# A change to a kernel

A Trainium2 kernel in raw Bass. Each change is traced through the code before it is run; then its result is given, and at the end why.

## The inputs

From the reference program:

~~~python
kernel_name = 'mk_sandwich_d1_jaxref_r4_687e42'
~~~

The reference program's inputs, by name, type and shape:

~~~text
L0_attn_x: float32 [8, 512, 256]
L0_attn_W_in: float32 [1088, 256]
L0_attn_dw_weight: float32 [512, 4]
L0_attn_dw_bias: float32 [512]
L0_attn_W_bc: float32 [4096, 512]
L0_attn_W_out: float32 [256, 512]
L0_attn_skip: float32 [512]
L0_attn_A_log: float32 [32, 32]
L0_attn_dt_bias: float32 [32]
L0_ffn_W1: float32 [1024, 256]
L0_ffn_b1: float32 [1024]
L0_ffn_W2: float32 [256, 1024]
L0_ffn_b2: float32 [256]
~~~

## The kernel

This version passes the check below. Parts that the changes do not touch are left out, as marked.

~~~python
from contextlib import ExitStack
import concourse.bass as bass
from concourse import mybir
F32 = mybir.dt.float32
ALU = mybir.AluOpType
ACT = mybir.ActivationFunctionType
AX = mybir.AxisListType
P = 128
B, T, D = 8, 512, 256
TT = T // P
KD = D // P
DI = 512
KI = DI // P
H, N, DH = 32, 32, 16
HP = P // N
HG = H // HP
NJ = 4
# ... lines 18 to 24 stand in the diff
EXP_CAP = 2e4
TINY = 1e-12
class Signal:
    def __init__(self, ctx, nc, name, per, step=1, credited=True):
        self.sem, self.per, self.step = ctx.enter_context(nc.semaphore(name)), per, step
        self.given = per if credited else 0
    def at(self, b, item):
        return (b * self.per + self.given + item + 1) * self.step
class Own:
    def __init__(self, sem):
        self.sem, self.n = sem, 0
    def one(self):
        self.n += 1
        return 1
# ... lines 39 to 42 left out
def project(nc, a, dram):
    with ExitStack() as ctx:
        def sb(name, shape):
            return ctx.enter_context(nc.sbuf_tensor(name, shape, F32))
        def sem(name):
            return ctx.enter_context(nc.semaphore(name))
        ident = sb("p_ident", [P, P])
# ... lines 50 to 62 left out
        conv = sb("conv", [P, KI, T])
        val = sb("val", [P, KI, T])
        gate = sb("gate", [P, KI, T])
# ... lines 66 to 76 stand in the diff
        ps_w = [ctx.enter_context(nc.psum_tensor(f"ps_w{k}", [P, T], F32)) for k in range(BANKS)]
        ps_l = ctx.enter_context(nc.psum_tensor("ps_l", [P, T], F32))
# ... lines 79 to 84 stand in the diff
        xn_ready = sig("xn_ready", TT)
        var_ready = sig("var_ready", 1)
        sd_ready = sig("sd_ready", 1)
# ... lines 88 to 109 left out
        with nc.Block() as block:
            @block.sync
            def _(sp):
                for dst, src in ((ident, a["ident"]), (taps, a["taps"]), (dw_bias, a["dw_bias"]),
                                 (skip, a["skip"]), (dt_bias, a["dt_bias"])):
                    sp.dma_start(dst.ap(), src).then_inc(consts_in, 16)
                sp.dma_start(w_in.ap(), a["w_inT"].rearrange("(k p) o -> p k o", p=P)).then_inc(consts_in, 16)
                for s in (compact_in, steps_stored, val_stored, gate_stored, svg_stored, u_stored):
                    sp.sem_inc(s.sem, s.given * s.step)
                with sp.Fori(0, B) as b:
                    sp.wait_ge(logit_ready.sem, logit_ready.at(b, 0))
                    for n in range(2):
                        sp.dma_start(compact[:, n, :], logits[n * H:(n + 1) * H, :].rearrange("h (c t) -> h c t", c=TT)
                                     ).then_inc(compact_in.sem, compact_in.step)
                    sp.wait_ge(gate_ready.sem, gate_ready.at(b, KI - 1))
                    sp.dma_start(dram["gateT"][b], gate.ap()).then_inc(gate_stored.sem, gate_stored.step)
                    sp.wait_ge(val_ready.sem, val_ready.at(b, KI - 1))
                    sp.dma_start(dram["valT"][b], val.ap()).then_inc(val_stored.sem, val_stored.step)
                    sp.wait_ge(steps_ready.sem, steps_ready.at(b, 0))
                    for name, src in (("n_alpha", n_alpha.ap()), ("beta", beta.ap()), ("dt", dt.ap()),
# ... lines 130 to 136 stand in the diff
                    sp.wait_ge(u_ready.sem, u_ready.at(b, TT - 1))
                    sp.dma_start(dram["u"][b], u.ap()).then_inc(u_stored.sem, u_stored.step)
                for s in (steps_stored, val_stored, gate_stored, svg_stored, u_stored):
                    sp.wait_ge(s.sem, s.at(B - 1, s.per - 1))
            @block.gpsimd
            def _(pool):
                with pool.Fori(0, B) as b:
# ... lines 144 to 146 left out
            def _(pe):
                for s in (xT_made, logit_made, tile_made, u_made):
                    pe.sem_inc(s.sem, s.given * s.step)
                pe.wait_ge(consts_in, 96)
                def transpose_xn(b):
                    pe.wait_ge(xn_ready.sem, xn_ready.at(b, TT - 1))
                    pe.wait_ge(xnT_ready.sem, xnT_ready.at(b, -1))
                    for k in range(KD):
                        for t in range(TT):
                            mm = pe.transpose(ps_x[k][:, t * P:(t + 1) * P], xn[:, t, k * P:(k + 1) * P], ident.ap())
                    mm.then_inc(xT_made.sem, xT_made.step)
                def tile(b, i):
# ... lines 159 to 164 left out
                    col = (DI + i * P) if i < KI else (i - KI) * P
                    for k in range(KD):
                        mm = pe.matmul(ps_w[i % BANKS].ap(), w_in[:, k, col:col + P], xnT[:, k, :],
                                       start=(k == 0), stop=(k == KD - 1))
                    mm.then_inc(tile_made.sem, tile_made.step)
                def body(b, last):
                    pe.wait_ge(xnT_ready.sem, xnT_ready.at(b, KD - 1))
                    pe.wait_ge(logit_ready.sem, logit_ready.at(b, -1))
                    for k in range(KD):
                        mm = pe.matmul(ps_l[0:2 * H, :], w_in[:, k, 2 * DI:2 * DI + 2 * H], xnT[:, k, :],
# ... lines 175 to 181 left out
                    for t in range(TT):
                        pe.wait_ge(val_ready.sem, val_ready.at(b, KI - 1))
                        pe.wait_ge(u_ready.sem, u_ready.at(b, t - 2))
                        for k in range(KI):
                            mm = pe.transpose(ps_u[t % 2][:, k * P:(k + 1) * P], val[:, k, t * P:(t + 1) * P], ident.ap())
# ... lines 187 to 239 left out
            def _(dve):
# ... lines 241 to 285 left out
                def step_sizes(b):
                    dve.wait_ge(one_ez_ready.sem, one_ez_ready.at(b, 0))
                    dve.wait_ge(steps_stored.sem, steps_stored.at(b, -1))
                    dve.tensor_scalar(kd.ap(), w.ap(), 1.0, TINY, ALU.subtract, ALU.max).then_inc(own.sem, own.one())
                    dve.wait_ge(own.sem, own.n)
                    dve.reciprocal(dt.ap(), kd.ap()).then_inc(own.sem, own.one())
                    dve.wait_ge(own.sem, own.n)
                    dve.tensor_tensor(dt.ap(), dt.ap(), ez.ap(), ALU.mult).then_inc(own.sem, own.one())
                    dve.wait_ge(exps_ready.sem, exps_ready.at(b, 2))
                    dve.tensor_scalar(kd.ap(), ek.ap(), 1.0, 1.0 / K_MAX, ALU.add, ALU.mult).then_inc(own.sem, own.one())
                    dve.wait_ge(own.sem, own.n)
                    dve.tensor_tensor(dt.ap(), dt.ap(), lz.ap(), ALU.mult).then_inc(own.sem, own.one())
                    dve.reciprocal(kd.ap(), kd.ap()).then_inc(own.sem, own.one())
                    dve.wait_ge(own.sem, own.n)
                    dve.tensor_scalar(dt.ap(), dt.ap(), DT_MIN, DT_MAX, ALU.max, ALU.min).then_inc(own.sem, own.one())
                    dve.wait_ge(own.sem, own.n)
                    dve.tensor_tensor(kd.ap(), kd.ap(), dt.ap(), ALU.mult).then_inc(own.sem, own.one())
# ... lines 303 to 315 stand in the diff
                    if not last:
                        layernorm(b + 1)
                    dve.wait_ge(val_ready.sem, val_ready.at(b, -1))
# ... lines 319 to 324 left out
                    for i in range(KI):
                        dve.wait_ge(val_ready.sem, val_ready.at(b, i))
                        dve.scalar_tensor_tensor(out=svg[:, i, :], in0=val[:, i, :], scalar=skip[:, i:i + 1],
                                                 in1=gate[:, i, :], op0=ALU.mult, op1=ALU.mult).then_inc(svg_ready.sem, svg_ready.step)
# ... lines 329 to 335 left out
                over_rows(dve, body)
def mix(nc, a, dram):
# ... lines 338 to 346 stand in the diff
        def ps(name):
            return ctx.enter_context(nc.psum_tensor("m_ps_" + name, [P, T], F32))
        def sem(name):
            return ctx.enter_context(nc.semaphore("m_" + name))
        def sig(name, per, step=1, credited=True):
            return Signal(ctx, nc, "m_" + name, per, step, credited)
# ... lines 353 to 367 stand in the diff
        raw = [sb(f"raw{s}", [P, NJ, T]) for s in range(2)]
        sq = sb("sq", [P, 2, T])
        scale = sb("scale", [P, NJ, T])
        rows_ = sb("rows", [P, T])
        compact = sb("compact", [P, SEG])
        factor = sb("factor", [P, SEG])
        k = [sb(f"k{s}", [P, 2, T]) for s in range(2)]
# ... lines 375 to 395 stand in the diff
        val_in = sig("val_in", 1, 16)
        u_in = [sig(f"u_in{s}", HG // 2, 16) for s in range(2)]
# ... lines 398 to 407 left out
        a_made = sig("a_made", HG * NJ)
        raw_ready = sig("raw_ready", HG * NJ)
        sq_ready = sig("sq_ready", HG * NJ)
        sums_made = sig("sums_made", HG * NJ)
# ... lines 412 to 415 left out
        scale_in = sig("scale_in", HG * HP, 16)
        scaled = sig("scaled", HG)
# ... lines 418 to 449 stand in the diff
                def heads(name, b, h, groups):
                    return dram[name][b].rearrange("(g h) t -> h g t", h=HP)[h, groups]
                def load_u(b, group):
                    heads_of_group = slice(group * HP * DH, (group + 1) * HP * DH)
                    sp.dma_start(u[:, group % 2], dram["u"][b][:, :, heads_of_group]
                                 ).then_inc(u_in[group % 2].sem, u_in[group % 2].step)
                def load_n_alpha(b, half):
                    groups = slice(half * HALF, (half + 1) * HALF)
                    for h in range(HP):
                        sp.dma_start(shear[h * N:(h + 1) * N, 1, groups, :],
                                     spread(heads("n_alpha", b, h, groups))).then_inc(n_alpha_in[half].sem, n_alpha_in[half].step)
                def load_beta(b, group):
                    for h in range(HP):
                        sp.dma_start(shear[h * N:(h + 1) * N, 0, group, :],
                                                           spread(dram["beta"][b, group * HP + h])).then_inc(beta_in[group].sem, beta_in[group].step)
                def load_e_end(b):
                    for h in range(HP):
                        sp.dma_start(e_end[h * N:(h + 1) * N, 0, :, :], spread(heads("e_end", b, h, slice(0, HG)))).then_inc(e_end_in.sem, e_end_in.step)
# ... lines 468 to 471 left out
                                     spread(dram["gd"][b, group * HP + h])).then_inc(d.sem, d.step)
# ... lines 473 to 508 left out
                def body(b, last):
                    for group in range(HG):
# ... lines 511 to 515 left out
                        if not last:
                            if group % HALF == 0:
                                sp.wait_ge(stepped.sem, stepped.at(b, group // HALF))
                                load_n_alpha(b + 1, group // HALF)
                            if group == LAST - 1:
                                sp.wait_ge(a_made.sem, a_made.at(b, HG * NJ - 1))
                                sp.dma_start(valT.ap(), dram["valT"][b + 1]).then_inc(val_in.sem, val_in.step)
                            load_beta(b + 1, group)
                        if not (last and group >= LAST - 1):
                            sp.wait_ge(coef_ready.sem, coef_ready.at(b, group))
                            load_gd(*((b, group + 2) if group < LAST - 1 else (b + 1, group + 2 - HG)))
                        if ahead:
                            sp.wait_ge(y_made.sem, y_made.at(b, group - 1))
# ... lines 529 to 531 left out
                    if not last:
                        load_e_end(b + 1)
# ... lines 534 to 540 stand in the diff
                def products(b, group, js):
                    for j in js:
# ... lines 543 to 546 left out
                        for kt in range(KI):
                            mm = pe.matmul(ps_a[j % 2].ap(), w_bc[:, j, kt, :], valT[:, kt, :],
                                           start=(kt == 0), stop=(kt == KI - 1))
                        mm.then_inc(a_made.sem, a_made.step)
                        if j:
                            sum_squares(b, group, j - 1)
                def sum_squares(b, group, j):
                    pe.wait_ge(sq_ready.sem, sq_ready.at(b, group * NJ + j))
# ... lines 555 to 607 stand in the diff
                                heads = slice(h * N, (h + 1) * N)
# ... lines 609 to 615 stand in the diff
                inner(0, 0, True)
                def body(b, last):
                    for group in range(HG):
                        more = not (last and group >= LAST - 1)
# ... lines 620 to 624 left out
                        if not (last and group == LAST):
# ... lines 626 to 628 left out
            def _(act):
# ... lines 630 to 643 left out
                def evacuate(b, group, j, loads=True):
# ... lines 645 to 647 left out
                    act.wait_ge(a_made.sem, a_made.at(b, group * NJ + j))
                    act.wait_ge(sums_made.sem, sums_made.at(b, group * NJ + j - 2))
                    act.activation(sq[:, j % 2, :], ps_a[j % 2].ap(), ACT.Square).then_inc(sq_ready.sem, sq_ready.step)
                    act.activation(raw[s][:, j, :], ps_a[j % 2].ap(), ACT.Copy).then_inc(raw_ready.sem, raw_ready.step)
# ... lines 652 to 654 left out
                def norms(b, group):
                    act.wait_ge(sums_made.sem, sums_made.at(b, group * NJ + NJ - 1))
                    act.wait_ge(compact_in.sem, compact_in.at(b, group * NJ - 1))
                    act.activation(rows_.ap(), ps_s.ap(), ACT.Sqrt).then_inc(norm_ready.sem, norm_ready.step)
                def copy_kT(b, group):
# ... lines 660 to 666 stand in the diff
                    act.activation(y.ap(), ps_y.ap(), ACT.Copy).then_inc(y_ready.sem, y_ready.step)
                    act.wait_ge(y_ready.sem, y_ready.at(b, group))
                    for h in range(HP):
                        act.dma_start(dram["yT"][b, group, h * DH:(h + 1) * DH, :],
                                      y[h * N:h * N + DH, :]).then_inc(y_stored.sem, y_stored.step)
# ... lines 672 to 721 left out
            def _(dve):
                for s in (stepped, sum_ready, rows_ready, scaled, raw_used, k_ready, q_ready, g_ready, dX_ready,
                          coef_ready, X_ready):
                    dve.sem_inc(s.sem, s.given * s.step)
                dve.memset(one.ap(), 1.0).then_inc(const_set, 1)
                dve.memset(e_end.ap(), 1.0).then_inc(const_set, 1)
                dve.memset(factor.ap(), 1.0).then_inc(const_set, 1)
                dve.memset(ps_y.ap(), 0.0).then_inc(const_set, 1)
                dve.memset(carry.ap(), 1.0).then_inc(const_set, 1)
                own = Own(own_dve)
                dve.wait_ge(const_set, 5)
                dve.memset(carry[:, :, 0:1], 0.0).then_inc(own.sem, own.one())
                for row in range(2):
                    for comp in range(2):
                        dve.memset(psi[:, row, comp, :, :, 0:1], 1.0 if row == comp else 0.0).then_inc(own.sem, own.one())
                dve.wait_ge(own.sem, own.n)
# ... lines 738 to 746 stand in the diff
                    dve.wait_ge(beta_scaled.sem, beta_scaled.at(b, half * HALF + HALF - 1))
                    dve.wait_ge(stepped.sem, stepped.at(b, half - 1))
                    dve.wait_ge(raw_used.sem, raw_used.at(b - 1, half * HALF + HALF - 1))
                    dve.wait_ge(coef_ready.sem, coef_ready.at(b - 1, half * HALF + HALF - 1))
                def step_psi(b, half, first, last):
                    for i in range(first, last):
                        t = i // 2
                        if i:
# ... lines 755 to 761 stand in the diff
                                                    prod[:, :, ::-1, :], ALU.add)
                            ins.then_inc(steps.sem, steps.one()) if t < C - 1 else ins.then_inc(stepped.sem, stepped.step)
                def step_rows(b, half, t):
                    before = steps.n
                    for row in range(2):
                        if t:
                            dve.wait_ge(steps.sem, before if row else before - 1)
                        dve.tensor_tensor(prod[:, row], psi_t[half][:, row, :, :, t], shear_t[half][:, :, :, t],
                                          ALU.mult).then_inc(steps.sem, steps.one())
                    for row in range(2):
                        dve.wait_ge(steps.sem, before + 1 + row)
                        ins = dve.tensor_tensor(psi_t[half][:, row, :, :, t + 1], psi_t[half][:, row, :, :, t],
                                                prod[:, row, ::-1, :], ALU.add)
                        ins.then_inc(steps.sem, steps.one()) if row == 0 or t < C - 1 else ins.then_inc(stepped.sem, stepped.step)
# ... lines 776 to 786 left out
                def scales(b, group, between):
                    dve.wait_ge(compact_in.sem, compact_in.at(b, (group + 1) * NJ - 1))
                    dve.tensor_scalar(compact.ap(), compact.ap(), NORM_EPS, None, ALU.add).then_inc(own.sem, own.one())
                    between(1)
                    dve.wait_ge(own.sem, own.n)
                    dve.reciprocal(compact.ap(), compact.ap()).then_inc(own.sem, own.one())
                    between(1)
                    dve.wait_ge(factor_in.sem, factor_in.at(b, 3 * (group + 1) - 1))
                    dve.wait_ge(own.sem, own.n)
                    dve.tensor_tensor(compact.ap(), compact.ap(), factor.ap(), ALU.mult).then_inc(rows_ready.sem, rows_ready.step)
                    between(1)
                start_psi(0, 0)
                for t in range(C):
                    if t == C // 2:
                        scales(0, 0, lambda n: None)
                    step_rows(0, 0, t)
                log_sum(0, 0)
                clear_counts()
                def body(b, last):
                    dve.wait_ge(e_end_in.sem, e_end_in.at(b, HP - 1))
                    for group in range(HG):
# ... lines 808 to 814 stand in the diff
                            nonlocal done
                            n = min(n, end_at - done)
                            if n and done == 0:
# ... lines 818 to 834 stand in the diff
                        b_scaled = own.n
                        advance(1)
                        dve.wait_ge(raw_ready.sem, raw_ready.at(b, group * NJ + 3))
                        dve.tensor_tensor(r4[:, 2:4, :], r4[:, 2:4, :], scale[:, 2:4, :], ALU.mult).then_inc(scaled.sem, scaled.step)
# ... lines 839 to 845 stand in the diff
                        kz_made = own.n
                        advance(1)
                        dve.tensor_tensor(by_chunk(kt), over_rows_of(r4[:, 1, :]),
                                          psi[:, :, 1, group, :, 1:], ALU.mult).then_inc(own.sem, own.one())
                        kx_made = own.n
                        advance(1)
                        dve.wait_ge(scaled.sem, scaled.at(b, group))
                        dve.wait_ge(det_ready.sem, det_ready.at(b, group))
                        dve.tensor_tensor(r4[:, 2:4, :], r4[:, 2:4, :],
                                          det[s].ap().unsqueeze(1).to_broadcast([P, 2, T]), ALU.mult).then_inc(own.sem, own.one())
                        c_scaled = own.n
                        advance(1)
                        dve.wait_ge(own.sem, kx_made)
                        dve.tensor_tensor(k[s].ap(), k[s].ap(), kt.ap(), ALU.add).then_inc(k_ready.sem, k_ready.step)
                        advance(1)
                        dve.wait_ge(own.sem, c_scaled)
                        dve.wait_ge(k_ready.sem, k_ready.at(b, group))
                        dve.tensor_tensor(by_chunk(kt), over_rows_of(r4[:, 2, :]),
                                          psi[:, :, 1, group, :, 1:], ALU.mult).then_inc(own.sem, own.one())
                        advance(1)
                        dve.tensor_tensor(by_chunk(q[s])[:, ::-1], over_rows_of(r4[:, 3, :]),
                                          psi[:, :, 0, group, :, 1:], ALU.mult).then_inc(raw_used.sem, raw_used.step)
                        cz_made = own.n
                        advance(1)
                        dve.wait_ge(own.sem, cz_made)
                        dve.wait_ge(raw_used.sem, raw_used.at(b, group))
                        dve.tensor_tensor(q[s][:, 0, :], kt[:, 1, :], q[s][:, 0, :], ALU.subtract).then_inc(own.sem, own.one())
                        advance(1)
# ... lines 874 to 910 stand in the diff
                                advance(1)
                                dve.wait_ge(own.sem, v_made)
                            into = V.ap() if c else dX[:, 0]
                            dve.tensor_tensor(cross.ap(), coef[:, :, :, c].unsqueeze(3).to_broadcast([P, 2, 2, DH]),
                                              into.unsqueeze(1).to_broadcast([P, 2, 2, DH]), ALU.mult).then_inc(own.sem, own.one())
                            cross_made = own.n
                            advance(1)
                            dve.wait_ge(own.sem, cross_made)
# ... lines 919 to 928 stand in the diff
    F32R = mybir.dt.float32r
    with ExitStack() as ctx:
        def sb(name, shape, dt=F32):
            return ctx.enter_context(nc.sbuf_tensor("f_" + name, shape, dt))
        def sem(name):
            return ctx.enter_context(nc.semaphore("f_" + name))
        def sig(name, per, step=1, credited=True):
            return Signal(ctx, nc, "f_" + name, per, step, credited)
        ident = sb("ident", [P, P])
# ... lines 938 to 949 left out
        half = sb("half", [P, 2])
# ... lines 951 to 961 left out
        on = sb("on", [P, TT, D])
# ... lines 963 to 970 left out
        ps_o = [ctx.enter_context(nc.psum_tensor(f"f_ps_o{k}", [P, 2, D], F32)) for k in range(2)]
        ps_x = [ctx.enter_context(nc.psum_tensor(f"f_ps_x{k}", [P, T], F32)) for k in range(KD)]
        ps_h = [ctx.enter_context(nc.psum_tensor(f"f_ps_h{k}", [P, T], F32)) for k in range(2)]
        ps_2 = [ctx.enter_context(nc.psum_tensor(f"f_ps_2{k}", [P, 2, D], F32)) for k in range(2)]
        consts_in = sem("consts_in")
        weights_in = sem("weights_in")
        const_set = sem("const_set")
        sums_made = sem("sums_made")
# ... lines 979 to 995 left out
        g_ready = sig("g_ready", KF)
# ... lines 997 to 1011 left out
        with nc.Block() as block:
# ... lines 1013 to 1057 left out
            def _(pe):
# ... lines 1059 to 1061 left out
                def project_out(b, s, t):
# ... lines 1063 to 1065 left out
                    for k in range(KI):
                        mm = pe.matmul(ps_o[t // 2][:, t % 2, :], y[s][:, k, t * P:(t + 1) * P], w_out[:, k, :],
# ... lines 1068 to 1070 left out
                def transpose_xn(b):
                    pe.wait_ge(xn_ready.sem, xn_ready.at(b, 0))
                    pe.wait_ge(xl_ready.sem, xl_ready.at(b, -1))
                    for k in range(KD):
                        for t in range(TT):
                            mm = pe.transpose(ps_x[k][:, t * P:(t + 1) * P], xn[:, t, k * P:(k + 1) * P], ident.ap())
# ... lines 1077 to 1086 left out
                def body(b, s, i, left):
                    pe.wait_ge(xl_ready.sem, xl_ready.at(b, KD - 1))
                    for f in range(KF):
                        pe.wait_ge(g_ready.sem, g_ready.at(b, f - 2))
                        for k in range(KD):
                            for part in (xh, xl):
                                mm = pe.matmul(ps_h[f % 2].ap(), t1[:, k, f * P:(f + 1) * P], part[:, k, :],
# ... lines 1094 to 1102 left out
                    for t in range(TT):
                        for f in range(KF):
                            for part in (gh, gl):
                                mm = pe.matmul(ps_2[t // 2][:, t % 2, :], part[:, f, t * P:(t + 1) * P], t2[:, f, :],
                                               start=(f == 0 and part is gh), stop=(f == KF - 1 and part is gl),
                                               skip_group_check=True)
# ... lines 1109 to 1162 left out
            def _(dve):
# ... lines 1164 to 1232 left out
                def body(b, s, i, left):
# ... lines 1234 to 1254 left out
                    dve.reciprocal(rstd[2].ap(), sd[2].ap()).then_inc(own.sem, own.one())
# ... lines 1256 to 1259 left out
                    dve.tensor_tensor(res.ap(), x1[s].ap(), o2.ap(), ALU.add).then_inc(res_ready.sem, res_ready.step)
# ... lines 1261 to 1263 left out
                rows(dve, body)
def build(nc, a, out):
    def scratch(name, *shape):
# ... lines 1267 to 1273 stand in the diff
    }
    project(nc, a, dram)
    mix(nc, a, dram)
    ffn(nc, a, dram, out)
_OUTS = [((B, T, D), "float32")]
def kernel(L0_attn_x, L0_attn_W_in, L0_attn_dw_weight, L0_attn_dw_bias, L0_attn_W_bc, L0_attn_W_out, L0_attn_skip,
# ... lines 1280 to 1287 left out
    steps = w_in[2 * DI:].reshape(H, 2, D)
# ... lines 1289 to 1313 left out
~~~

## The check

Each version is built for the chip and then run in the instruction-level simulator with its race detector on. The run must end, and the outputs must be finite and agree with the reference within bounds. A version can fail by a data race, a semaphore race, a deadlock, NaN or inf, wrong values, a read of memory that it has not written, or a refusal by the build. The simulator fills memory that was never written with NaN and refuses most reads of bytes that still belong to an earlier tile.

## Change 1, to the kernel above

~~~diff
--- before.py
+++ after.py
@@ -18,7 +18,9 @@
 TAPS = 4
 FF = 1024
 KF = FF // P
-C = P
+C = 64
+NC = T // C
+PAIRS = NC // 2
 LN_EPS = 1e-5
 NORM_EPS = 1e-8
 DT_MIN, DT_MAX, K_MAX = 1e-4, 0.1, 0.5
@@ -66,11 +68,12 @@
         svg = sb("svg", [P, KI, T])
         u = sb("p_u", [P, TT, DI])
         logits = sb("logits", [2 * H, T])
-        compact = sb("p_compact", [P, 2, C])
+        compact = sb("p_compact", [P, 2, P])
         ez, ek, lz, w, dt, kd, zero, e_inv, n_alpha, beta = (
-            sb(name, [P, C]) for name in ("ez", "ek", "lz", "w", "dt", "kd", "zero", "e_inv", "n_alpha", "beta"))
-        gd = sb("gd", [P, C])
-        E = sb("E", [P, C + 1])
+            sb(name, [P, P]) for name in ("ez", "ek", "lz", "w", "dt", "kd", "zero", "e_inv", "n_alpha", "beta"))
+        gd = sb("gd", [P, P])
+        E = sb("E", [P, 2, C + 1])
+        e_last = sb("e_last", [P, 2])
         eps = sb("p_eps", [P, 1])
         ps_x = [ctx.enter_context(nc.psum_tensor(f"ps_x{k}", [P, T], F32)) for k in range(KD)]
         BANKS = 3
@@ -79,6 +82,8 @@
         ps_u = [ctx.enter_context(nc.psum_tensor(f"ps_u{k}", [P, T], F32)) for k in range(2)]
         def sig(name, per, step=1, credited=True):
             return Signal(ctx, nc, "p_" + name, per, step, credited)
+        def halves(v):
+            return v.ap().rearrange("p (c t) -> p c t", c=2)
         consts_in = sem("p_consts_in")
         const_set = sem("p_const_set")
         x_in = sig("x_in", 1, 16, credited=False)
@@ -130,7 +135,7 @@
                                       ("e_inv", e_inv.ap()), ("gd", gd.ap())):
                         sp.dma_start(dram[name][b].rearrange("h (c t) -> (h c) t", c=TT), src
                                      ).then_inc(steps_stored.sem, steps_stored.step)
-                    sp.dma_start(dram["e_end"][b].rearrange("h (c o) -> (h c) o", o=1), e_inv[:, C - 1:C]
+                    sp.dma_start(dram["e_end"][b].rearrange("h (c o) -> (h c) o", o=2), e_last.ap()
                                  ).then_inc(steps_stored.sem, steps_stored.step)
                     sp.wait_ge(svg_ready.sem, svg_ready.at(b, KI - 1))
                     sp.dma_start(dram["svgT"][b], svg.ap()).then_inc(svg_stored.sem, svg_stored.step)
@@ -303,13 +308,16 @@
                     dve.wait_ge(own.sem, own.n)
                     dve.tensor_scalar(kd.ap(), kd.ap(), 1.0, None, ALU.add).then_inc(own.sem, own.one())
                     dve.wait_ge(own.sem, own.n)
-                    dve.tensor_tensor_scan(E[:, 1:], kd.ap(), zero.ap(), 1.0, ALU.mult, ALU.add).then_inc(own.sem, own.one())
-                    dve.wait_ge(own.sem, own.n)
-                    dve.reciprocal(e_inv.ap(), E[:, 1:]).then_inc(own.sem, own.one())
-                    dve.tensor_tensor(beta.ap(), dt.ap(), E[:, 0:C], ALU.mult).then_inc(own.sem, own.one())
+                    for c in range(2):
+                        dve.tensor_tensor_scan(E[:, c, 1:], halves(kd)[:, c, :], halves(zero)[:, c, :], 1.0,
+                                               ALU.mult, ALU.add).then_inc(own.sem, own.one())
+                    dve.wait_ge(own.sem, own.n)
+                    dve.reciprocal(halves(e_inv), E[:, :, 1:]).then_inc(own.sem, own.one())
+                    dve.tensor_tensor(halves(beta), halves(dt), E[:, :, 0:C], ALU.mult).then_inc(own.sem, own.one())
                     dve.wait_ge(own.sem, own.n)
                     dve.scalar_tensor_tensor(out=n_alpha.ap(), in0=dt.ap(), scalar=-1.0, in1=e_inv.ap(),
                                              op0=ALU.mult, op1=ALU.mult).then_inc(own.sem, own.one())
+                    dve.tensor_copy(e_last.ap(), halves(e_inv)[:, :, C - 1]).then_inc(own.sem, own.one())
                     dve.wait_ge(own.sem, own.n)
                     dve.tensor_tensor(gd.ap(), n_alpha.ap(), beta.ap(), ALU.mult).then_inc(steps_ready.sem, steps_ready.step)
                 def body(b, last):
@@ -338,9 +346,7 @@
     LAST = HG - 1
     HALF = HG // 2
     SEG = NJ * HP * T // P
-    STEPS = (33, 33, 33, 29)
-    MID_STEPS, LATE_STEPS = 18, 6
-    assert sum(STEPS) == C
+    STEPS = C // HALF
     with ExitStack() as ctx:
         def sb(name, shape):
             return ctx.enter_context(nc.sbuf_tensor("m_" + name, shape, F32))
@@ -353,15 +359,14 @@
         ident = sb("ident", [P, P])
         head_sum = sb("head_sum", [P, N])
         causal = sb("causal", [P, C])
-        head_block = sb("head_block", [P, HP, DH])
-        carry = sb("carry", [P, TT, C])
+        carry = sb("carry", [P, NC, C])
         A = sb("A", [P, HG])
         nA = sb("nA", [P, HG])
         one = sb("one", [P, 1])
-        psi = sb("psi", [P, 2, 2, HG, TT, C + 1])
+        psi = sb("psi", [P, 2, 2, HG, NC, C + 1])
         shear = sb("shear", [P, 2, HG, T])
-        prod = sb("prod", [P, 2, 2, HALF * TT])
-        e_end = sb("e_end", [P, 2, HG, TT])
+        prod = sb("prod", [P, 2, 2, HALF * NC])
+        e_end = sb("e_end", [P, 2, HG, NC])
         w_bc = sb("w_bc", [P, NJ, KI, P])
         valT = sb("valT", [P, KI, T])
         u = sb("u", [P, 2, TT, HP * DH])
@@ -375,21 +380,20 @@
         q = [sb(f"q{s}", [P, 2, T]) for s in range(2)]
         det = [sb(f"det{s}", [P, T]) for s in range(2)]
         kt = sb("kt", [P, 2, T])
-        g = sb("g", [P, HP, T])
-        kT = sb("kT", [P, 2, (TT - 1) * P])
-        dX = sb("dX", [P, TT - 1, 2, DH])
-        X = sb("X", [P, TT - 1, 2, DH])
+        g = sb("g", [P, HP, PAIRS * C])
+        kT = sb("kT", [P, 2, T])
+        dX = sb("dX", [P, NC - 1, 2, DH])
+        X = sb("X", [P, NC - 1, 2, DH])
         cross = sb("cross", [P, 2, 2, DH])
         V = sb("V", [P, 2, DH])
-        end = sb("end", [P, 2, TT])
-        coef = sb("coef", [P, 2, 2, TT])
+        end = sb("end", [P, 2, NC])
+        coef = sb("coef", [P, 2, 2, NC])
         y = sb("y", [P, T])
         ps_a = [ps(f"a{n}") for n in range(2)]
         ps_s = ps("s")
-        ps_g = [ps(f"g{n}") for n in range(HP)]
+        ps_g = ctx.enter_context(nc.psum_tensor("m_ps_g", [P, HP, T], F32))
         ps_y = ps("y")
-        KW = (TT - 1) * P
-        ps_dX = ps_y[:, 0:(TT - 1) * 2 * DH]
+        ps_dX = ps_y[:, 0:(NC - 1) * 2 * DH]
         consts_in = sem("consts_in")
         const_set = sem("const_set")
         w_in = [sig(f"w_in{j}", HG, 16) for j in range(NJ)]
@@ -418,32 +422,37 @@
         raw_used = sig("raw_used", HG)
         k_ready = sig("k_ready", HG)
         q_ready = sig("q_ready", HG)
-        g_made = sig("g_made", HG * HP)
-        g_ready = sig("g_ready", HG * HP)
+        g_made = sig("g_made", HG)
+        g_ready = sig("g_ready", HG * 2)
         kT_made = sig("kT_made", HG * 2)
         kT_ready = sig("kT_ready", HG * 2)
         dX_made = sig("dX_made", HG)
         dX_ready = sig("dX_ready", HG)
+        passed = sem("passed")
+        even_states = sig("even_states", HG)
+        even_outputs = sig("even_outputs", HG)
         coef_ready = sig("coef_ready", HG)
-        X_ready = sig("X_ready", HG * (TT - 1))
+        X_ready = sig("X_ready", HG * (NC - 1))
         y_made = sig("y_made", HG)
         y_ready = sig("y_ready", HG)
         y_stored = sig("y_stored", HG * HP, 16)
         steps_dve, own_dve = sem("steps_dve"), sem("own_dve")
         def chunks(v):
-            return v.rearrange("p (c t) -> p c t", c=TT)
+            return v.rearrange("p (c t) -> p c t", c=NC)
         def by_chunk(v):
-            return v.ap().rearrange("p r (c t) -> p r c t", c=TT)
+            return v.ap().rearrange("p r (c t) -> p r c t", c=NC)
         def over_rows_of(v):
-            return chunks(v).unsqueeze(1).to_broadcast([P, 2, TT, C])
+            return chunks(v).unsqueeze(1).to_broadcast([P, 2, NC, C])
         def spread(src, parts=N):
             return src.unsqueeze(0).to_broadcast([parts, *src.shape])
         with nc.Block() as block:
             @block.sync
             def _(sp):
-                for dst, name in ((ident, "ident"), (head_sum, "head_sum"), (causal, "causal"), (A, "a_log")):
+                for dst, name in ((ident, "ident"), (head_sum, "head_sum"), (A, "a_log")):
                     sp.dma_start(dst.ap(), a[name]).then_inc(consts_in, 16)
-                sp.dma_start(head_block.ap().rearrange("p h d -> p (h d)"), a["head_block"]).then_inc(consts_in, 16)
+                for odd in range(2):
+                    half = slice(odd * C, (odd + 1) * C)
+                    sp.dma_start(causal[half, :], a["causal"][half, half]).then_inc(consts_in, 16)
                 for s in (*w_in, val_in, *u_in, *n_alpha_in, *beta_in, *gd_in, e_end_in, factor_in, compact_in, rows_stored,
                           scale_in):
                     sp.sem_inc(s.sem, s.given * s.step)
@@ -534,7 +543,7 @@
                 over_rows(sp, body)
             @block.tensor
             def _(pe):
-                for s in (a_made, sums_made, g_made, kT_made, dX_made, y_made):
+                for s in (a_made, sums_made, g_made, kT_made, dX_made, y_made, even_states, even_outputs):
                     pe.sem_inc(s.sem, s.given * s.step)
                 pe.wait_ge(consts_in, 80)
                 pe.wait_ge(const_set, 5)
@@ -555,53 +564,64 @@
                     pe.wait_ge(norm_ready.sem, norm_ready.at(b, group - 1))
                     pe.matmul(ps_s[j * N:(j + 1) * N, :], head_sum.ap(), sq[:, j % 2, :],
                               start=True, stop=True, skip_group_check=True).then_inc(sums_made.sem, sums_made.step)
+                def rows_of(c):
+                    return slice(c % 2 * C, (c % 2 + 1) * C)
                 def scores(s):
-                    for c in range(TT):
-                        cols = slice(c * C, (c + 1) * C)
+                    for c in range(NC):
+                        cols, into = slice(c * C, (c + 1) * C), slice(c // 2 * C, (c // 2 + 1) * C)
                         for part in range(2):
                             for h in range(HP):
                                 heads = slice(h * N, (h + 1) * N)
-                                mm = pe.matmul(ps_g[h][:, cols], k[s][heads, part, cols], q[s][heads, part, cols],
+                                mm = pe.matmul(ps_g[rows_of(c), h, into], k[s][heads, part, cols], q[s][heads, part, cols],
                                                start=(part == 0), stop=(part == 1), skip_group_check=True)
-                                if c == TT - 1 and part == 1:
-                                    mm.then_inc(g_made.sem, g_made.step)
+                    mm.then_inc(g_made.sem, g_made.step)
+                def chunk_states(s, odd):
+                    for c in range(odd, NC - 1, 2):
+                        for part in range(2):
+                            for h in range(HP):
+                                col, heads = (c * 2 + part) * DH, slice(c // 2 * P + h * N, c // 2 * P + (h + 1) * N)
+                                mm = pe.matmul(ps_y[h * N:(h + 1) * N, col:col + DH], kT[rows_of(c), part, heads],
+                                               u[rows_of(c), s, c // 2, h * DH:(h + 1) * DH], start=True, stop=True,
+                                               skip_group_check=True)
+                    return mm
                 def inner(b, group, ahead):
                     s = group % 2
                     pe.wait_ge(k_ready.sem, k_ready.at(b, group))
-                    pe.wait_ge(g_ready.sem, g_ready.at(b, group * HP - 1))
+                    pe.wait_ge(g_ready.sem, g_ready.at(b, group * 2 - 1))
                     for part in range(2):
-                        for c in range(TT - 1):
-                            mm = pe.transpose(ps_g[part][:, c * P:(c + 1) * P],
-                                              k[s][:, part, c * C:(c + 1) * C], ident.ap())
+                        for pair in range(PAIRS):
+                            mm = pe.transpose(ps_g[:, part, pair * P:(pair + 1) * P],
+                                              k[s][:, part, pair * P:(pair + 1) * P], ident.ap())
                         mm.then_inc(kT_made.sem, kT_made.step)
                     if ahead:
                         sum_squares(b, group + 1, NJ - 1)
                     pe.wait_ge(kT_ready.sem, kT_ready.at(b, group * 2 + 1))
                     pe.wait_ge(u_in[s].sem, u_in[s].at(b, group // 2))
                     pe.wait_ge(y_ready.sem, y_ready.at(b, group - 1))
-                    for c in range(TT - 1):
-                        for part in range(2):
-                            for h in range(HP):
-                                col = (c * 2 + part) * DH
-                                mm = pe.matmul(ps_y[h * N:(h + 1) * N, col:col + DH],
-                                               kT[:, part, c * P + h * N:c * P + (h + 1) * N],
-                                               u[:, s, c, h * DH:(h + 1) * DH], start=True, stop=True,
-                                               skip_group_check=True)
-                    mm.then_inc(dX_made.sem, dX_made.step)
+                    pe.sem_inc(passed, 1)
+                    chunk_states(s, 0).then_inc(even_states.sem, even_states.step)
                     pe.wait_ge(q_ready.sem, q_ready.at(b, group))
                     scores(s)
+                    pe.wait_ge(even_states.sem, even_states.at(b, group))
+                    pe.sem_inc(passed, 1)
+                    chunk_states(s, 1).then_inc(dX_made.sem, dX_made.step)
+                def inner_outputs(s, odd):
+                    for c in range(odd, NC, 2):
+                        for h in range(HP):
+                            mm = pe.matmul(ps_y[h * N:h * N + DH, c * C:(c + 1) * C],
+                                           u[rows_of(c), s, c // 2, h * DH:(h + 1) * DH],
+                                           g[rows_of(c), h, c // 2 * C:(c // 2 + 1) * C],
+                                           start=(c == 0), stop=True, skip_group_check=True)
+                    return mm
                 def outputs(b, group):
                     s = group % 2
-                    pe.wait_ge(g_ready.sem, g_ready.at(b, group * HP + HP - 1))
+                    pe.wait_ge(g_ready.sem, g_ready.at(b, group * 2 + 1))
                     pe.wait_ge(dX_ready.sem, dX_ready.at(b, group))
-                    for c in range(TT):
-                        cols = slice(c * C, (c + 1) * C)
-                        if c == TT - 1:
-                            pe.wait_ge(X_ready.sem, X_ready.at(b, (group + 1) * (TT - 1) - 1))
-                        for h in range(HP):
-                            pe.matmul(ps_y[h * N:h * N + DH, cols], u[:, s, c, h * DH:(h + 1) * DH], g[:, h, cols],
-                                      start=(c == 0), stop=False, skip_group_check=True)
-                    for c in range(1, TT):
+                    pe.sem_inc(passed, 1)
+                    inner_outputs(s, 0).then_inc(even_outputs.sem, even_outputs.step)
+                    pe.wait_ge(X_ready.sem, X_ready.at(b, (group + 1) * (NC - 1) - 1))
+                    pe.sem_inc(passed, 1)
+                    for c in range(1, NC):
                         cols = slice(c * C, (c + 1) * C)
                         for part in range(2):
                             for h in range(HP):
@@ -609,7 +629,9 @@
                                 mm = pe.matmul(ps_y[h * N:h * N + DH, cols], X[heads, c - 1, part, :],
                                                q[s][heads, part, cols], start=False, stop=(part == 1),
                                                skip_group_check=True)
-                    mm.then_inc(y_made.sem, y_made.step)
+                    pe.wait_ge(even_outputs.sem, even_outputs.at(b, group))
+                    pe.sem_inc(passed, 1)
+                    inner_outputs(s, 1).then_inc(y_made.sem, y_made.step)
                 products(0, 0, range(NJ))
                 sum_squares(0, 0, NJ - 1)
                 products(0, 1, range(NJ))
@@ -660,7 +682,7 @@
                     for part in range(2):
                         act.wait_ge(kT_made.sem, kT_made.at(b, group * 2 + part))
                         act.wait_ge(dX_made.sem, dX_made.at(b, group - 1))
-                        act.activation(kT[:, part, :], ps_g[part][:, 0:KW], ACT.Copy).then_inc(kT_ready.sem, kT_ready.step)
+                        act.activation(kT[:, part, :], ps_g[:, part, :], ACT.Copy).then_inc(kT_ready.sem, kT_ready.step)
                 def store_y(b, group):
                     act.wait_ge(y_made.sem, y_made.at(b, group))
                     act.wait_ge(y_stored.sem, y_stored.at(b, group * HP - 1))
@@ -738,9 +760,9 @@
                 dve.sem_clear(own.sem)
                 own.n = 0
                 steps = Own(steps_dve)
-                psi_t = [psi.ap().rearrange("p r k g c t -> p r k (g c) t")[:, :, :, n * HALF * TT:(n + 1) * HALF * TT, :]
+                psi_t = [psi.ap().rearrange("p r k g c t -> p r k (g c) t")[:, :, :, n * HALF * NC:(n + 1) * HALF * NC, :]
                          for n in range(2)]
-                shear_t = [shear.ap().rearrange("p k g (c t) -> p k (g c) t", c=TT)[:, :, n * HALF * TT:(n + 1) * HALF * TT, :]
+                shear_t = [shear.ap().rearrange("p k g (c t) -> p k (g c) t", c=NC)[:, :, n * HALF * NC:(n + 1) * HALF * NC, :]
                            for n in range(2)]
                 def start_psi(b, half):
                     dve.wait_ge(n_alpha_in[half].sem, n_alpha_in[half].at(b, HP - 1))
@@ -755,7 +777,7 @@
                             dve.wait_ge(steps.sem, steps.n)
                         if i % 2 == 0:
                             dve.tensor_tensor(prod.ap(), psi_t[half][:, :, :, :, t],
-                                              shear_t[half][:, :, :, t].unsqueeze(1).to_broadcast([P, 2, 2, HALF * TT]),
+                                              shear_t[half][:, :, :, t].unsqueeze(1).to_broadcast([P, 2, 2, HALF * NC]),
                                               ALU.mult).then_inc(steps.sem, steps.one())
                         else:
                             ins = dve.tensor_tensor(psi_t[half][:, :, :, :, t + 1], psi_t[half][:, :, :, :, t],
@@ -808,7 +830,7 @@
                         s = group % 2
                         r4 = raw[s]
                         psi_b, half, slot = (b, 1, group) if group < HALF else (b + 1, 0, group - HALF)
-                        done, end_at = 2 * sum(STEPS[:slot]), 2 * sum(STEPS[:slot + 1])
+                        done, end_at = 2 * slot * STEPS, 2 * (slot + 1) * STEPS
                         if last and half == 0:
                             done = end_at
                         def advance(n):
@@ -818,17 +840,6 @@
                                 start_psi(psi_b, half)
                             step_psi(psi_b, half, done, done + n)
                             done += n
-                        def advance_rows(n):
-                            nonlocal done
-                            if done < end_at:
-                                advance(done % 2)
-                            for i in range(min(n, end_at - done) // 2):
-                                if i == 0:
-                                    dve.wait_ge(steps.sem, steps.n)
-                                if done == 0:
-                                    start_psi(psi_b, half)
-                                step_rows(psi_b, half, done // 2)
-                                done += 2
                         dve.wait_ge(scale_in.sem, scale_in.at(b, (group + 1) * HP - 1))
                         dve.wait_ge(raw_ready.sem, raw_ready.at(b, group * NJ + 1))
                         dve.tensor_tensor(r4[:, 0:2, :], r4[:, 0:2, :], scale[:, 0:2, :], ALU.mult).then_inc(own.sem, own.one())
@@ -839,7 +850,7 @@
                         advance(1)
                         dve.wait_ge(own.sem, b_scaled)
                         dve.wait_ge(kT_made.sem, kT_made.at(b, 2 * (group - 2) + 1))
-                        dve.wait_ge(g_made.sem, g_made.at(b, (group - 1) * HP - 1))
+                        dve.wait_ge(g_made.sem, g_made.at(b, group - 2))
                         dve.wait_ge(y_made.sem, y_made.at(b, group - 2))
                         dve.tensor_tensor(by_chunk(k[s]), over_rows_of(r4[:, 0, :]),
                                           psi[:, :, 0, group, :, 0:C], ALU.mult).then_inc(own.sem, own.one())
@@ -874,37 +885,33 @@
                         dve.tensor_tensor(q[s][:, 1, :], q[s][:, 1, :], kt[:, 0, :], ALU.subtract).then_inc(q_ready.sem, q_ready.step)
                         advance(1)
                         det_end = chunks(det[s].ap())[:, :, C - 1]
-                        dve.tensor_tensor(end.ap(), det_end.unsqueeze(1).to_broadcast([P, 2, TT]), e_end[:, :, group, :],
+                        dve.tensor_tensor(end.ap(), det_end.unsqueeze(1).to_broadcast([P, 2, NC]), e_end[:, :, group, :],
                                           ALU.mult).then_inc(own.sem, own.one())
                         end_made = own.n
                         advance(1)
                         dve.wait_ge(own.sem, end_made)
                         dve.tensor_tensor(coef.ap(), psi[:, ::-1, ::-1, group, :, C].rearrange("p r k c -> p k r c"),
-                                          end.ap().unsqueeze(2).to_broadcast([P, 2, 2, TT]),
+                                          end.ap().unsqueeze(2).to_broadcast([P, 2, 2, NC]),
                                           ALU.mult).then_inc(coef_ready.sem, coef_ready.step)
                         advance(1)
-                        def mask(h):
-                            dve.wait_ge(g_made.sem, g_made.at(b, group * HP + h))
-                            dve.wait_ge(y_made.sem, y_made.at(b, group - 1))
-                            dve.tensor_tensor(chunks(g[:, h, :]), chunks(ps_g[h].ap()),
-                                              causal.ap().unsqueeze(1).to_broadcast([P, TT, C]),
+                        if not (last and group == LAST):
+                            scales(b, group + 1, advance)
+                        dve.wait_ge(y_made.sem, y_made.at(b, group - 1))
+                        for two in range(2):
+                            heads = slice(two * 2, two * 2 + 2)
+                            dve.wait_ge(g_made.sem, g_made.at(b, group))
+                            dve.tensor_tensor(g[:, heads, :].rearrange("p h (c t) -> p h c t", c=PAIRS),
+                                              ps_g[:, heads, 0:PAIRS * C].rearrange("p h (c t) -> p h c t", c=PAIRS),
+                                              causal.ap().unsqueeze(1).unsqueeze(1).to_broadcast([P, 2, PAIRS, C]),
                                               ALU.mult).then_inc(g_ready.sem, g_ready.step)
                             advance(1)
-                        advance_rows(MID_STEPS)
-                        for h in range(2):
-                            mask(h)
-                        advance_rows(LATE_STEPS)
-                        if not (last and group == LAST):
-                            scales(b, group + 1, advance)
                         dve.wait_ge(dX_made.sem, dX_made.at(b, group))
                         dve.tensor_copy(dX.ap().rearrange("p c r d -> p (c r d)"), ps_dX).then_inc(dX_ready.sem, dX_ready.step)
                         advance(1)
-                        for h in range(2, HP):
-                            mask(h)
                         dve.wait_ge(dX_ready.sem, dX_ready.at(b, group))
                         dve.wait_ge(coef_ready.sem, coef_ready.at(b, group))
                         dve.wait_ge(y_made.sem, y_made.at(b, group - 1))
-                        for c in range(TT - 1):
+                        for c in range(NC - 1):
                             if c:
                                 dve.tensor_tensor(V.ap(), dX[:, c], X[:, c - 1], ALU.add).then_inc(own.sem, own.one())
                                 v_made = own.n
@@ -919,10 +926,10 @@
                             flat = cross.ap().rearrange("p o i d -> p (o i) d")
                             dve.tensor_tensor(X[:, c], flat[:, 0:4:3], flat[:, 1:3], ALU.subtract).then_inc(X_ready.sem, X_ready.step)
                             advance(1)
-                            dve.wait_ge(X_ready.sem, X_ready.at(b, group * (TT - 1) + c))
+                            dve.wait_ge(X_ready.sem, X_ready.at(b, group * (NC - 1) + c))
                         if not (last and group == LAST):
                             log_sum(b, group + 1)
-                        advance_rows(end_at - done)
+                        advance(end_at - done)
                     clear_counts()
                 over_rows(dve, body)
 def ffn(nc, a, dram, out):
@@ -1267,7 +1274,7 @@
         return nc.dram_tensor("scratch_" + name, shape, F32, kind="Internal").ap()
     dram = {
         "n_alpha": scratch("n_alpha", B, H, T), "beta": scratch("beta", B, H, T), "dt": scratch("dt", B, H, T),
-        "e_inv": scratch("e_inv", B, H, T), "gd": scratch("gd", B, H, T), "e_end": scratch("e_end", B, H, TT),
+        "e_inv": scratch("e_inv", B, H, T), "gd": scratch("gd", B, H, T), "e_end": scratch("e_end", B, H, NC),
         "valT": scratch("valT", B, P, KI, T), "gateT": scratch("gateT", B, P, KI, T),
         "svgT": scratch("svgT", B, P, KI, T), "u": scratch("u", B, P, TT, DI),
         "norm": scratch("norm", 2, NJ * HP, T), "yT": scratch("yT", B, HG, HP * DH, T),
~~~

### Trace

1. Hunks in order.
- Constants: `C = 64`, `NC = 8`, `PAIRS = 4`.
- `project`: step tiles stay `[P, P]`; `E` becomes `[P, 2, 65]`; new `e_last`, `halves`; `e_end` is stored from `e_last`; two scans; a copy into `e_last`.
- `mix`: `STEPS = 16`; `head_block` goes; `carry`, `psi`, `prod`, `e_end`, `dX`, `X`, `end`, `coef` take NC; `g` is `[P, 4, 256]`, `kT` `[P, 2, 512]`; `ps_g` is one four-bank tensor; `ps_dX` is 224 columns.
- Signals: `g_made` per HG, `g_ready` per 2·HG, new `passed`, `even_states`, `even_outputs`.
- SP: `causal` comes in two loads.
- PE: `rows_of`, `scores`, `chunk_states`, `inner_outputs`, new order in `inner` and `outputs`.
- ACT: `copy_kT` copies 512 columns.
- DVE: `advance_rows` goes, two masks of two heads, X loop to NC−1.
- Scratch `e_end` is `[B, H, 8]`.

2. `project`. Partition (h, c) holds tokens c·128.., so `halves` gives chunks 2c and 2c+1. The store `"h (c o) -> (h c) o", o=2` puts `e_last[:, o]` at chunk 2c+o, matching. The copy reads `e_inv` after the `own` wait that follows the reciprocal, and the next `own` wait precedes the `gd` product that raises `steps_ready`. The next row's copy lies behind `steps_stored.at(b, -1)`, with the store count unchanged.

3. Is `E[:, 1, 0]` written? `beta` reads `E[:, :, 0:C]` and the scans write only `E[:, c, 1:]`. The initialisation of `E` lies in lines left out and the diff does not touch it. A whole-tile memset covers both halves; a one-column form written for a 2-D tile may not. The printed lines do not decide this.

4. Constants and space. `consts_in`: three loads plus two `causal` halves give 5·16 = 80, equal to `pe.wait_ge(consts_in, 80)`. `causal[64:128]` takes the diagonal block `a["causal"][half, half]`, the same 64×64 triangle. Any remaining use of `head_block` would be in omitted lines. PSUM: 2 + 1 + 4 + 1 = 8 banks. SBUF: `psi` grows from 4·8·4·129·4 = 66048 to 4·8·8·65·4 = 66560 bytes, `kT` by 1 KiB, `g` shrinks by 4 KiB; the net is down.

5. Step counts. `STEPS = 16`, so each slot runs 32 half-steps, slots 0..3 end at 32, 64, 96, 128 = 2·C. The waits of `advance_rows` were `steps` and `start_psi`; `advance` carries `start_psi` at `done == 0` and `step_psi` carries the `steps` wait for `i > 0`. The closing `advance(end_at - done)` finishes the slot.

6. Signal counts. `g_made`: one increment per group, the mask waits `at(b, group)`, the `k[s]` write waits `at(b, group - 2)`, formerly `(group-1)·HP − 1`, the same group. `g_ready`: two per group; `inner` waits `group*2 - 1`, `outputs` waits `group*2 + 1`. `X_ready`: 7 per group, `outputs` waits item `(group+1)·7 − 1`. `even_states` and `even_outputs` are credited in the PE list; at b=0, group 0 the wait is 0 + 8 + 0 + 1 = 9, credit 8 plus one. `passed` is incremented 5·64 = 320 times and never waited on; the Trainium skill does not say a semaphore's range.

7. Deadlock? PE: `scores` needs `q_ready(g)`, raised by DVE before its masks. DVE then waits `g_made(g)`, `dX_made(g)`, both from `inner(g)`. `scales(b, group+1)` needs the chain from `sum_squares(b, group+1, 3)`, issued early in `inner`. `outputs` waits `g_ready`, `dX_ready`, `X_ready`, all raised by DVE without needing `y_made(g)`. No cycle appears in these lines.

8. Row tiles on `ps_g`. `scores` contracts over partitions h·32 and writes bank h, output partitions 0..63 or 64..127: one row tile per bank. Each (c, h) has `start` on part 0 and adds part 1 before the next `start` in that bank; chunk c=1 clears only quadrants 2–3. Banks 0–1 are overwritten only after `kT_ready.at(b, group*2+1)`. The DVE masks read after `g_made`, raised on the last matmul; the Trainium skill, TensorE: Matmul & The Clock Gate, states that matmuls end in program order. The second mask (banks 2–3) is covered for the next transposes by `g_ready.at(b, group*2 - 1)`.

9. Values. `g[rows_of(c), h, c//2·64..]` holds keys of chunk c on partitions c%2·64; `u[rows_of(c), s, c//2]` holds tokens (c//2)·128 + (c%2)·64.., which is chunk c. `kT[rows_of(c), part, c//2·128 + h·32..]` matches the pair transposes. State columns run (c·2+part)·16 up to 224 for c=6, equal to `ps_dX`.

10. Row tiles on `ps_y`, states. Even chunks use rows 0..63, odd chunks rows 64..127, same bank and quadrants. The Trainium skill, PSUM — Partial Sum Buffer, states that writes from different row tiles of one tiling mode into one bank × quadrant collide unless software orders them. `pe.wait_ge(even_states...)` closes this pair. A later `start=True` clears bits only, so the even columns keep their data. `outputs` writes after `dX_ready`.

11. Row tiles on `ps_y`, outputs. The order is: even inner outputs (rows 0..63, 64-row tile), X·q (rows h·32, 32-row tile), wait `even_outputs`, odd inner outputs (rows 64..127). Written-bits: `start` at c=0 clears quadrant h; c=2,4,6 overwrite; X·q adds on even columns and overwrites odd ones at part 0; odd outputs then add. The sums are right.

12. Is X·q ordered against its neighbours? For h=2, quadrant 2: the even outputs come from rows 0..63, X·q from rows 64..95. Between them stand only the `X_ready` wait and `sem_inc(passed, 1)`. For h=0: X·q uses rows 0..31, odd outputs rows 64..127, quadrant 0, columns 64..127 in both at c=1. The wait between names `even_outputs`, which does not cover the X·q matmuls. These pairs are of different tiling modes (64-row against 32-row); the measured collision concerns one mode, and the Trainium skill does not say what holds across modes. Whether the detector flags the pair is not decided by the printed lines.

13. DVE neighbours. The masks write `g` after `y_made.at(b, group-1)`; the two write disjoint heads. Each has one PSUM input and four dims. `causal` broadcast is `[P, 2, 4, 64]`, matching. `dX` is read after `dX_ready`; `ps_y` is read by DVE after `dX_made` and by ACT after `y_made`, with PE held by `y_ready.at(b, group-1)`.

14. Weighing. No fault is certain from the printed lines. Ranked: first the cross-mode writes into `ps_y` of step 12, a possible bank conflict; then the unseen initialisation of `E[:, 1, 0]`; then a builder refusal of a new operand. The riskiest new access is the odd inner output into `ps_y`, closed against the even outputs by `pe.wait_ge(even_outputs.sem, even_outputs.at(b, group))` and against X·q by no wait. The forecast is a pass, with a race as the likeliest alternative.

Verdict before the run: it passes the check (chance of passing: 58 in 100).

### Result

The version passed the check. It also gave the right result on a Trainium2 chip.

## Why change 1 passed

A near version failed with a data race:

~~~text
PsumBankConflict: PSUM bank conflict (core 0): PE WRITE(m_ps_y) and the earlier PE WRITE(m_ps_y) both use PSUM bank 7, partitions 0-31, and nothing orders them: the earlier instruction is PE instruction #413 and engine PE is only synchronized with PE instructions through #383. PSUM collision: two Tensor Engine matmuls from different row tiles (stationary operands at SBUF partitions 0 and 64, tiling mode 64x32) write the same PSUM bank quadrant (partitions 0-31 and 0-31) without ordering. The PE array runs different row tiles of one tiling mode concurrently; on trn2 this is NRT error 1004 (PSUM_COLLISION) at 4 or more fp32 columns per matmul and silently wrong sums at 1-2 columns.
[cut]
~~~

From that version to this one:

~~~diff
--- before.py
+++ after.py
@@ -429,4 +429,7 @@
         dX_made = sig("dX_made", HG)
         dX_ready = sig("dX_ready", HG)
+        passed = sem("passed")
+        even_states = sig("even_states", HG)
+        even_outputs = sig("even_outputs", HG)
         coef_ready = sig("coef_ready", HG)
         X_ready = sig("X_ready", HG * (NC - 1))
@@ -541,5 +544,5 @@
             @block.tensor
             def _(pe):
-                for s in (a_made, sums_made, g_made, kT_made, dX_made, y_made):
+                for s in (a_made, sums_made, g_made, kT_made, dX_made, y_made, even_states, even_outputs):
                     pe.sem_inc(s.sem, s.given * s.step)
                 pe.wait_ge(consts_in, 80)
@@ -596,8 +599,10 @@
                     pe.wait_ge(u_in[s].sem, u_in[s].at(b, group // 2))
                     pe.wait_ge(y_ready.sem, y_ready.at(b, group - 1))
-                    pe.wait_ge(consts_in, 80)
-                    chunk_states(s, 0)
+                    pe.sem_inc(passed, 1)
+                    chunk_states(s, 0).then_inc(even_states.sem, even_states.step)
                     pe.wait_ge(q_ready.sem, q_ready.at(b, group))
                     scores(s)
+                    pe.wait_ge(even_states.sem, even_states.at(b, group))
+                    pe.sem_inc(passed, 1)
                     chunk_states(s, 1).then_inc(dX_made.sem, dX_made.step)
                 def inner_outputs(s, odd):
@@ -613,8 +618,8 @@
                     pe.wait_ge(g_ready.sem, g_ready.at(b, group * 2 + 1))
                     pe.wait_ge(dX_ready.sem, dX_ready.at(b, group))
-                    pe.wait_ge(consts_in, 80)
-                    inner_outputs(s, 0)
+                    pe.sem_inc(passed, 1)
+                    inner_outputs(s, 0).then_inc(even_outputs.sem, even_outputs.step)
                     pe.wait_ge(X_ready.sem, X_ready.at(b, (group + 1) * (NC - 1) - 1))
-                    pe.wait_ge(consts_in, 80)
+                    pe.sem_inc(passed, 1)
                     for c in range(1, NC):
                         cols = slice(c * C, (c + 1) * C)
@@ -625,4 +630,6 @@
                                                q[s][heads, part, cols], start=False, stop=(part == 1),
                                                skip_group_check=True)
+                    pe.wait_ge(even_outputs.sem, even_outputs.at(b, group))
+                    pe.sem_inc(passed, 1)
                     inner_outputs(s, 1).then_inc(y_made.sem, y_made.step)
                 products(0, 0, range(NJ))
~~~

With `C = 64`, even chunks contract over partitions 0..63 and odd chunks over 64..127. `chunk_states` and `inner_outputs` therefore each write `ps_y` from two row tiles into the same quadrants. The kernel before the change contracted these over all 128 partitions and had no such pair.

The rule comes from the Trainium skill, PSUM — Partial Sum Buffer: different row tiles of one tiling mode must not write one bank × quadrant without software ordering. The message agrees.

Two lines keep it right: `pe.wait_ge(even_states.sem, even_states.at(b, group))` and `pe.wait_ge(even_outputs.sem, even_outputs.at(b, group))`. Each waits for an increment on the last even matmul. The repair also turns three `pe.wait_ge(consts_in, 80)` lines into `pe.sem_inc(passed, 1)` and adds two more of these. No printed line waits on `passed`, so it orders none of these matmuls by a wait; the two waits without it: not run.

The near version ran `chunk_states(s, 0)`, `scores(s)` and `chunk_states(s, 1)` with only the `q_ready` wait between them, which says nothing about the even matmuls. Its message names `m_ps_y`, bank 7, partitions 0-31, stationary operands at 0 and 64, mode 64x32. That fits head 0. The message does not name the pair. It is likely the states pair, which `inner(0, 0, True)` reaches first. The outputs pair without its wait alone: not run.

The X·q matmuls use 32-row tiles, another mode, and no wait orders them before the odd outputs. The detector accepted that, and the chip run gave the right result.

The trace in hindsight. Step 10 decided it: it named the row-tile rule and the `even_states` wait, likely the pair in the near version's message. Step 14 named the `even_outputs` wait.

Step 12's cross-mode pair, ranked first among the risks, stands in the passing version. The detector did not flag it and the chip result was right, which shows one run, not a rule.

Step 3 (`E[:, 1, 0]`), step 4 (other uses of `head_block`) and step 7 (the chain behind `scales`) rested on left-out lines; the pass settles them. It also settles step 6's doubt over 320 increments of `passed` for this run.

To carry over. When a change shrinks a contraction to part of the 128 partitions, list the matmuls of one tiling mode that write the same PSUM bank × quadrant from different start partitions. Check that between them stands a PE wait from which the completion of the earlier group's last matmul follows, or an explicit drain, since program order on PE does not keep them apart.
